# A change to a kernel

A Trainium2 kernel in raw Bass. Each change is traced through the code before it is run; then its result is given, and at the end why.

## The inputs

From the reference program:

~~~python
kernel_name = 'mk_adj_ffn_d1_adj_r2_80bec1'
~~~

The reference program's inputs, by name, type and shape:

~~~text
x: float32 [2048, 512]
adj: float32 [2048, 2048]
L0_gnn_adj_scaling_factor: float32 []
L0_gnn_weight: float32 [512, 512]
L0_gnn_wgt_alpha: float32 []
L0_gnn_act_alpha: float32 []
L0_gnn_act_alpha2: float32 []
L0_ffn_Wr: float32 [512, 16]
L0_ffn_br: float32 [16]
L0_ffn_W1: float32 [16, 512, 512]
L0_ffn_b1: float32 [16, 512]
L0_ffn_g1: float32 [16, 512]
L0_ffn_be1: float32 [16, 512]
L0_ffn_W2: float32 [16, 512, 512]
L0_ffn_b2: float32 [16, 512]
~~~

## The kernel

This version passes the check below. Parts that the changes do not touch are left out, as marked.

~~~python
from contextlib import ExitStack
import numpy as np
import concourse.bass as bass
from concourse import mybir
ALU = mybir.AluOpType
ACT = mybir.ActivationFunctionType
F32 = mybir.dt.float32
F32R = mybir.dt.float32r
I32 = mybir.dt.int32
AX_X = mybir.AxisListType.X
P = 128
N = 2048
D = 512
E = 16
T = N // P
C = D // P
# ... lines 17 to 22 left out
assert SURE + BLOCKS * 4 == SLOTS // 2 - 2
# ... lines 24 to 79 left out
def constants():
# ... lines 81 to 95 left out
    ahead = (mine == 1) * (page == 0)
    before = (np.arange(E)[None, None, :] < mine[:, :, None]) * ~ahead[:, :, None]
    own = np.arange(E)[None, None, :] == mine[:, :, None]
    sums = np.concatenate([before, own, np.ones((P, 1, E))], 1)
    more = np.concatenate([(mine == 0) * (page > 0) + ahead + page, np.zeros((P, 3))], 1)
    put("plan_mask", np.concatenate([sums, more[:, :, None]], 2).reshape(P, 5 * (E + 1)) / P)
    put("page", (p % PAGES)[:, None])
    put("least", P * np.where(np.arange(E) < 2, 2, 1)[None, :])
    put("first_row", (p == 0)[:, None])
    begin = page == np.where(mine < 2, 1, 0)
    starts = begin * (mine > 0) * (mine < E - 1)
    put("word_of", np.concatenate([mine - (E - 1) + E * starts, mine - (E - 1), begin + ahead - 1], 1))
# ... lines 108 to 113 left out
class Chain:
    def __init__(self, eng, sem):
        self.eng, self.sem = eng, sem
# ... lines 117 to 127 left out
    def leave(self, trips):
        assert self.n == self.per, (self.n, self.per)
        self.base, self.n, self.i = self.base + trips * self.per, 0, None
def gnn_moe_program(nc, x, adj_steps, gnn_w, scalars, wr, br, w1, b1, g1, be1, w2, b2, consts, xn_rows, bias_dram, out):
    with ExitStack() as ctx:
        usable = nc.sbuf_usable_end
        first = (nc.sbuf_base + 31) // 32 * 32
        where = [first]
        def place(name, shape, dt):
            size = int(np.prod(shape[1:])) * 4
            t = nc.alloc_sbuf_tensor_at(name, shape, dt, offset=where[0])
            where[0] += (size + 31) // 32 * 32
            assert where[0] <= usable, (name, where[0], usable)
            return t
        def sem(name):
            return ctx.enter_context(nc.semaphore(name))
        k_sb = place("k_sb", [P, CONSTS], F32)
        sc = place("sc", [P, 4], F32)
        g1_sb = place("g1_sb", [P, E * C], F32)
        be1_sb = place("be1_sb", [P, E * C], F32)
        br_sb = place("br_sb", [P, E], F32)
        wr_sb = place("wr_sb", [P, C * E], F32)
# ... lines 150 to 157 stand in the diff
        x_st = place("x_st", [P, 2, 6], F32)
        x_pow = place("x_pow", [P, T], F32)
        mv = place("mv", [P, T, 2], F32)
        rstd = place("rstd", [P, T, 2], F32)
        tok_i = place("tok_i", [P, TAB], I32)
        scat_i = place("scat_i", [P, TAB], I32)
        gate = place("gate", [P, TAB + 1], F32)
        top = place("top", [P, T, 8], F32)
        mask = place("mask", [P, TOP, T, E], F32)
        chosen = place("chosen", [P, T, E], F32R)
        so_far = place("so_far", [P, T + 1, E], F32R)
        cand = place("cand", [P, TOP * TQ * E], F32)
        low = place("low", [P, TOP, TQ], F32)
        placed = place("placed", [P, 2, TOP, TQ], F32)
        where_f = place("where_f", [P, 2, 2, TOP, TQ], F32)
        gates = place("gates", [P, 4, T], F32)
        dense = place("dense", [P, T, E], F32)
        scratch = place("scratch", [P, T, E], F32)
        tri_r = place("tri_r", [P, P], F32R)
        ones_r = place("ones_r", [P, P], F32R)
        ident_r = place("ident_r", [P, P], F32R)
        first_r = place("first_r", [P, E], F32R)
        tab_rows = place("tab_rows", [P, 2 * E * PAGES], F32R)
        tab_sb = place("tab_sb", [P, 2, P], F32)
        word_r = place("word_r", [P, 2 * 3], F32R)
        fields = place("fields", [P, 3 * TAB], F32)
        words_f = place("words_f", [P, SLOTS // 2], F32)
        sel = place("sel", [P, 2, TAB], F32R)
        dumps = place("dumps", [P, TAB], F32)
        pages_f = place("pages_f", [P, 2, E + 1], F32)
        picks = place("picks", [P, 5, E + 1], F32)
        pl = place("pl", [P, 16], F32)
        used_i = place("used_i", [P, 1], I32)
# ... lines 191 to 202 stand in the diff
        xq_lo = place("xq_lo", [P, 2, D], F32R)
        w_int = place("w_int", [P, C * D], F32R)
        gw_raw = place("gw_raw", [P, C * D], F32)
        relu_sb = place("relu_sb", [P, 2, D], F32)
        x_at = where[0]
        x_sb = place("x_sb", [P, T, D], F32)
        xg_at = where[0]
        xn = place("xn", [P, 2, D], F32)
        xn_t = place("xn_t", [P, 2, D], F32)
        b_raw = place("b_raw", [P, D], F32)
        end_gnn = where[0]
        bias_row1 = place("bias_row1", [P, 4 * D], F32R)
        bias_rows2 = place("bias_rows2", [P, 4 * D], F32)
        e_xg = place("e_xg", [P, ROW], F32)
        e_h_hat = e_xg[:, 0:D]
        e_gate = place("e_gate", [P, 1], F32)
        e_small = place("e_small", [P, 16], F32)
        e_tok = place("e_tok", [P, 4], I32)
        where[0] = end_gnn - D * 4
        e_g = place("e_g", [P, D], F32)
        e_y = e_g[:, :]
        where[0] = xg_at
# ... lines 225 to 230 stand in the diff
        where[0] = end_fixed
        xt_hi = place("xt_hi", [P, 2, D], F32R)
        xt_lo = place("xt_lo", [P, 2, D], F32R)
        h_hat = place("h_hat", [P, 2, D], F32)
        g_sb = place("g_sb", [P, 2, D], F32)
        gt_hi = place("gt_hi", [P, 2, D], F32R)
        gt_lo = place("gt_lo", [P, 2, D], F32R)
        y_sb = place("y_sb", [P, 2, D], F32)
        idx_s = place("idx_s", [P, 3], I32)
        h_stats = place("h_stats", [P, 2, 6], F32)
        h_mv = place("h_mv", [P, 2, 2], F32)
        h_rs = place("h_rs", [P, 2, 4], F32)
        assert where[0] <= end_sup
        where[0] = raw_at
        hit_row0 = place("hit_row0", [P, 2 * TQ, P], F32R)
# ... lines 246 to 255 stand in the diff
                w_split[:, bass.ds((e & 1) * (4 * C * D) + at, D)]
        def w_parts(n, low, e, first=0, count=C):
            at = PART_AT[n][low] * (C * D) + first * D
            return w_split[:, e % 2 * (4 * C * D) + at:e % 2 * (4 * C * D) + at + count * D] if isinstance(e, int) else \
                w_split[:, bass.ds((e & 1) * (4 * C * D) + at, count * D)]
        ps = ctx.enter_context(nc.psum_tensor("ps", [P, 8, D], F32))
        def const(name):
            a, b = COLS[name]
            return k_sb[:, a:b]
        consts_in = sem("consts_in")
        tables_in = sem("tables_in")
        scalars_in = sem("scalars_in")
        small_in = sem("small_in")
        gw_in = [sem(f"gw_in{h}") for h in range(2)]
        x_in = [sem(f"x_in{i}") for i in range(len(X_LOADS))]
        adj_in = [sem(f"adj_in{i}") for i in range(2)]
        dve_own = sem("dve_own")
        pool_own = sem("pool_own")
        pool_turn = sem("pool_turn")
        dve_turn = sem("dve_turn")
        sp_turn = sem("sp_turn")
# ... lines 277 to 305 left out
        bias_ok = sem("bias_ok")
        bias_out = sem("bias_out")
        gate_d = sem("gate_d")
        exp_ok = sem("exp_ok")
        gate_parts = sem("gate_parts")
        dense_ok = sem("dense_ok")
        gates_out = sem("gates_out")
        picked = sem("picked")
        ranks = sem("ranks")
        placed_ok = sem("placed_ok")
        hits_ok = sem("hits_ok")
        rows_hit = sem("rows_hit")
        last_rows_hit = sem("last_rows_hit")
        rounded = sem("rounded")
        tab_rows_ok = sem("tab_rows_ok")
        table_mm = sem("table_mm")
        tab_ok = sem("tab_ok")
        sel_ok = sem("sel_ok")
        compact_mm = sem("compact_mm")
        words_mm = sem("words_mm")
# ... lines 326 to 331 stand in the diff
        gathered = [sem(f"gathered{i}") for i in range(2)]
        first_in = [sem(f"first_in{i}") for i in range(2)]
        x_tp = sem("x_tp")
        x_hi_ok = sem("x_hi_ok")
        x_lo_ok = sem("x_lo_ok")
        idx_ok = sem("idx_ok")
        rows_ok = sem("rows_ok")
        mm1 = sem("mm1")
        h_var = sem("h_var")
        h_rstd = sem("h_rstd")
        h_hat_ok = sem("h_hat_ok")
        h_tp = sem("h_tp")
        gelu_ok = sem("gelu_ok")
        g_hi_ok = sem("g_hi_ok")
        g_lo_ok = sem("g_lo_ok")
        mm2 = sem("mm2")
        y_ok = sem("y_ok")
        y_cleared = sem("y_cleared")
        y_seeded = sem("y_seeded")
        scattered = [sem(f"scattered{i}") for i in range(2)]
# ... lines 352 to 396 left out
        def load_plan(eng, j):
            return eng.value_load(plan[0:1, bass.ds(j, 1)], min_val=0, max_val=2 ** 24 - 1)
        def load_begins(eng, j):
            return eng.value_load(begins[0:1, bass.ds(j, 1)], min_val=0, max_val=3)
# ... lines 401 to 405 left out
        def _(sp):
            sp.dma_start(sc[:, :], scalars).then_inc(scalars_in, 16)
            for h in range(2):
                at = slice(h * 2 * D, (h + 1) * 2 * D)
                sp.dma_start(gw_raw[:, at], gnn_w[:, at]).then_inc(gw_in[h], 16)
            sp.dma_start(k_sb[:, 0:FIRST_CONSTS], consts[:, 0:FIRST_CONSTS]).then_inc(consts_in, 16)
            def load_x(i):
                t0, n = X_LOADS[i]
                sp.dma_start(x_sb[:, t0:t0 + n, :].rearrange("p t d -> p (t d)"),
                             x[:, t0 * D:(t0 + n) * D]).then_inc(x_in[i], 16)
            def load_adj(n):
                return sp.dma_start(adj_raw[:, n % 2, :], adj_steps[n * P:(n + 1) * P, :]).then_inc(adj_in[n % 2], 16)
            def give_gates(b):
                t0, n = GATED[b]
                sp.wait_ge(dense_ok, b + 1)
                sp.dma_start(xn_rows[t0 * P:(t0 + n) * P, D:ROW].rearrange("(t p) e -> p t e", p=P),
                             dense[:, t0:t0 + n, :]).then_inc(gates_out, 16)
            load_x(0)
            load_x(1)
            load_x(2)
            load_adj(0)
            sp.dma_start(k_sb[:, FIRST_CONSTS:CONSTS], consts[:, FIRST_CONSTS:CONSTS]).then_inc(tables_in, 16)
            load_x(3)
            load_adj(1)
            load_x(4)
            w_dram = (w1, w2)
            HALF = C * D // 2
            def load_half(n, h, at, par):
                sp.dma_start(w_raw[:, n, par, h * HALF:(h + 1) * HALF],
# ... lines 435 to 451 stand in the diff
                    sp.dma_start(bias_dram[:, h, :], half[0:E, :].bitcast(F32)).then_inc(bias_out, 16)
            def first_weights(i):
                n, e, h = i // 2 % 2, i // 4, i % 2
                if e and not h:
                    sp.wait_ge(raw_in[n], 32)
                load_half(n, h, slice(e * P, (e + 1) * P), e)
            def first_biases():
# ... lines 459 to 465 stand in the diff
                sp.wait_ge(adj_lo_ok, n - 1)
                load_adj(n)
                w = n - STEPS
                if 0 <= w < 6:
                    first_weights(w)
                if w == BIAS_OUT_IN:
                    store_biases()
                if w == BIAS_IN:
                    first_biases()
                if w == 14:
                    give_gates(0)
                if w == 19:
                    give_gates(1)
# ... lines 479 to 501 stand in the diff
            pool.dma_start(g1_sb[:, :], g1).then_inc(small_in, 16)
            pool.dma_start(be1_sb[:, :], be1).then_inc(small_in, 16)
            pool.dma_start(br_sb[:, :], br).then_inc(small_in, 16)
            pool.dma_start(wr_sb[:, :], wr).then_inc(small_in, 16)
            neg_half = const("neg_half")
            own.link(pool.memset(b_raw[:, :], 0.0))
            pool.dma_start(b_raw[0:E, :], b1).then_inc(bias_in, 16)
            pool.wait_ge(consts_in, 16)
            def x_scale(t):
                pool.wait_ge(x_var, t + 1)
                own.link(pool.tensor_tensor(x_pow[:, t:t + 1], x_pow[:, t:t + 1], neg_half, ALU.pow))
                pool.tensor_scalar(rstd[:, t, :], rstd[:, t, :], x_pow[:, t:t + 1], None, ALU.mult).then_inc(x_rstd, 1)
            def w_scale():
                pool.wait_ge(w_var, 1)
                own.link(pool.tensor_tensor(small[:, 13:14], small[:, 12:13], neg_half, ALU.pow))
                pool.tensor_scalar(small[:, 20:22], small[:, 20:22], small[:, 13:14], None, ALU.mult).then_inc(w_rstd, 1)
            x_scale(0)
            w_scale()
            for t in range(1, T):
                x_scale(t)
                if t == AHEAD + 1:
                    pool.memset(bias_row1[:, :].bitcast(F32), 0.0).then_inc(bias_zero, 1)
# ... lines 524 to 541 left out
            def dense_gates(b):
                t0, n = GATED[b]
                tiles = slice(t0, t0 + n)
# ... lines 545 to 550 left out
            def last_gates():
                t0, n = GATED[3]
                tiles = slice(t0, t0 + n)
# ... lines 554 to 557 left out
            def row_hits(b, first, last):
                pool.wait_ge(placed_ok, b + 1)
                if not b:
                    pool.wait_ge(split_lo[0], 1)
# ... lines 562 to 570 left out
            def early_gather():
# ... lines 572 to 575 left out
                pool.indirect_dma_start(e_xg[:, :], None, xn_rows[0:EARLY_TILES * P, :],
                                        bass.IndirectOffsetOnAxis(ap=e_tok[:, 0:1], axis=0)).then_inc(e_in, 16)
                pool.indirect_dma_start(xg0[:, :], None, xn_rows[0:EARLY_TILES * P, :],
                                        bass.IndirectOffsetOnAxis(ap=e_tok[:, 1:2], axis=0)).then_inc(first_in[0], 16)
# ... lines 580 to 584 left out
            def early_scatter():
                pool.wait_ge(e_y_ok, 1)
                pool.indirect_dma_start(
                    out, bass.IndirectOffsetOnAxis(ap=e_tok[:, 2:3], axis=0),
# ... lines 589 to 605 left out
            def gather(s):
                to, landed = {1: (xg1[:, :], first_in), 4: (e_xg[:, :], first_in)}.get(s, (xg[:, s % 2, :], gathered))
                return pool.indirect_dma_start(
                    to, None, xn_rows,
                    bass.IndirectOffsetOnAxis(ap=tok_i[:, s:s + 1], axis=0)).then_inc(landed[s % 2], 16)
# ... lines 611 to 628 left out
            def add_rows(at, par):
                pool.sem_inc(pool_turn, 1)
                pool.indirect_dma_start(
                    out, bass.IndirectOffsetOnAxis(ap=at, axis=0),
# ... lines 633 to 664 left out
            pool.tensor_copy(idx_s[:, :], scat_i[:, bass.ds(rest * 2 + 1, 3)]).then_inc(idx_ok, 1)
# ... lines 666 to 672 left out
        def _(act):
            def hi_step(par, arrived, before):
# ... lines 675 to 677 left out
                act.activation(adj_hi[:, par, :], adj_raw[:, par, :], ACT.Copy, scale=small[:, 0:1]).then_inc(adj_hi_ok, 1)
            def scale_x(t):
# ... lines 680 to 682 left out
                act.activation(xq[:, t % 2, :], x_sb[:, t, :], ACT.Identity, scale=rstd[:, t, 0:1],
                               bias=rstd[:, t, 1:2]).then_inc(x_scaled, 1)
            def scale_w(c):
                act.activation(gw_raw[:, c * D:(c + 1) * D], gw_raw[:, c * D:(c + 1) * D], ACT.Identity,
                               scale=small[:, 20:21], bias=small[:, 21:22]).then_inc(w_scaled, 1)
            def g_hi(t, par):
                act.wait_ge(xq_t, t + 1)
                act.activation(xq_hi[:, par, :], side_bank(par), ACT.Copy, bias=-MAGIC).then_inc(xq_hi_ok, 1)
# ... lines 691 to 695 left out
            def norm_xn(t):
# ... lines 697 to 700 left out
                act.activation(xn[:, t % 2, :], x_sb[:, t, :], ACT.Identity, scale=rstd[:, t, 0:1],
                               bias=rstd[:, t, 1:2]).then_inc(xn_ok, 1)
# ... lines 703 to 709 left out
            def finish_t(t):
                act.wait_ge(xn_tp, t + 1)
                act.activation(xn_t[:, t % 2, :], norm_bank(t), ACT.Copy).then_inc(xn_t_ok, 1)
            scale_x(0)
            act.wait_ge(w_rstd, 1)
            scale_w(1)
            scale_x(1)
            g_hi(0, 0)
            scale_w(2)
            scale_w(3)
            g_hi(1, 1)
            scale_x(2)
            scale_x(3)
            for m in range(STEPS):
                for t in (2 * m, 2 * m + 1):
                    g_relu(t, t % 2)
                    if t + 2 < T:
                        g_hi(t + 2, t % 2)
                    if t + 4 < T:
                        scale_x(t + 4)
                    if t == 2 * m + 1:
                        hi_step(m % 2, 16 * (m // 2 + 1), None if m < 2 else m - 1)
            act.wait_ge(tables_in, 16)
            def gate_exp(b):
                t0, n = BATCHES[b]
# ... lines 735 to 741 stand in the diff
                act.activation(w_parts(n, 0, e), w_raw[:, n, e, :], ACT.Copy).then_inc(split_hi[n], 1)
            def early_x_hi():
                act.wait_ge(e_x_tp, 1)
                act.activation(e_x_hi[:, :], e_x_ps, ACT.Copy).then_inc(e_x_hi_ok, 1)
                act.activation(e_gate[:, :], e_xg[:, D:D + 1], ACT.Copy)
            def early_h_hat():
                act.wait_ge(e_rstd, 1)
# ... lines 749 to 755 stand in the diff
                act.wait_ge(e_h_tp, 1)
                for c in range(C):
                    ins = act.activation(e_g[:, c * P:(c + 1) * P], e_h_t_ps[:, c * P:(c + 1) * P], ACT.Gelu,
                                         scale=g1_sb[:, c:c + 1], bias=be1_sb[:, c:c + 1])
                ins.then_inc(e_gelu_ok, 1)
                act.wait_ge(e_gelu_ok, 1)
                act.activation(e_g_hi[:, :], e_g[:, :], ACT.Copy).then_inc(e_g_hi_ok, 1)
            def early_gated():
                act.wait_ge(e_mm2, 1)
                act.activation(e_y, e_y_ps, ACT.Copy, scale=e_gate[:, 0:1]).then_inc(e_y_ok, 1)
            for w in range(WINDOWS):
                n = STEPS + w
                hi_step(n % 2, 16 * (n // 2 + 1), n - 1)
                if w == 4:
                    finish_t(2)
                for t in range(T):
                    if normed_in(t) == w:
                        norm_xn(t)
                        store_xn(t)
                for t in range(T):
                    if copied_in(t) == w and t != 2:
# ... lines 777 to 784 left out
            def slot_x_hi(s, par):
                act.wait_ge(x_tp, s + 1)
                act.activation(xt_hi[:, par, :], xt_ps(par), ACT.Copy).then_inc(x_hi_ok, 1)
            def slot_gate(s, par, e):
                rows = {0: xg0, 1: xg1, 4: e_xg}.get(s, xg[:, par, :]) if isinstance(s, int) else xg[:, par, :]
                act.activation(gate[:, s + 1:s + 2] if isinstance(s, int) else gate[:, bass.ds(s + 1, 1)],
                               rows[:, bass.ds(e + D, 1)], ACT.Copy).then_inc(gate_ok, 1)
# ... lines 792 to 794 left out
            finish_t(T - 2)
            act.wait_ge(small_in, 64)
            act.wait_ge(last_xn_ok, 1)
            store_xn(T - 1)
            finish_t(T - 1)
            early_seed()
            early_h_hat()
            slot_x_hi(0, 0)
            slot_gate(0, 0, 1)
            gate_exp(4)
            act.preload_act_table(ACT.Gelu)
            early_gelu()
            act.wait_ge(table_mm, 4)
            act.activation(tab_rows[:, :], table_ps, ACT.Copy).then_inc(tab_rows_ok, 1)
            act.wait_ge(table_mm, len(BATCHES))
            act.activation(tab_sb[:, :, :], table_t_ps, ACT.Copy).then_inc(tab_ok, 1)
            early_hi(1, 1)
            def gated(n, par, landed):
                act.wait_ge(mm2, n + 1)
                act.wait_ge(scattered[par], landed)
# ... lines 815 to 824 stand in the diff
            rest = act.value_load(pairs[0:1, 0:1], min_val=E // 2 - 2, max_val=SLOTS // 2 - 2)
            slot_x_hi(1, 1)
            slot_gate(1, 1, expert_in(word, 1))
            def slot_gelu(s, par, e):
                act.wait_ge(h_tp, s + 1)
                for c in range(C):
                    ins = act.activation(g_sb[:, par, c * P:(c + 1) * P], ht_ps(par)[:, c * P:(c + 1) * P],
                                         ACT.Gelu, scale=g1_sb[:, bass.ds(e * C + c, 1)],
                                         bias=be1_sb[:, bass.ds(e * C + c, 1)])
                ins.then_inc(gelu_ok, 1)
# ... lines 835 to 841 stand in the diff
                e_s, e_a = expert_in(word, par), expert_in(word, par + 2)
                slot_seed(s, par, e_s)
                slot_gelu(s, par, e_s)
                if not last:
                    slot_x_hi(s + 3, 1 - par)
                    slot_gate(s + 3, 1 - par, expert_in(word, par + 3))
                gated(s - 1, 1 - par, landed)
                if not last:
                    split_next(0, e_a, starts_in(word, par + 2))
                split_next(1, e_s, starts_in(word, par))
            act.sem_inc(y_ok, 2)
            act.wait_ge(y_cleared, 2)
            slot_seed(0, 0, expert_in(word, 0))
            slot_gelu(0, 0, expert_in(word, 0))
            slot_x_hi(2, 0)
            slot_gate(2, 0, expert_in(word, 2))
            slot_x_hi(3, 1)
            slot_gate(3, 1, expert_in(word, 3))
            split_next(0, expert_in(word, 2), starts_in(word, 2))
            split_next(1, expert_in(word, 0), starts_in(word, 0))
# ... lines 862 to 866 left out
            with act.Fori(1, SURE + 1) as j:
                act_pair(j)
            with act.Fori(0, BLOCKS) as b:
                with act.If(b * 4 < rest - SURE):
                    with act.Fori(0, 4) as i:
# ... lines 872 to 881 left out
            act.sem_inc(all_landed, 1)
        @block.vector
        def _(dve):
# ... lines 885 to 920 left out
            def round_w(c):
                at = slice(c * D, (c + 1) * D)
# ... lines 923 to 941 left out
            def lo_step(par, n):
                dve.wait_ge(adj_hi_ok, n)
                dve.scalar_tensor_tensor(adj_lo[:, par, :], adj_raw[:, par, :], small[:, 0:1], adj_hi[:, par, :].bitcast(F32),
# ... lines 945 to 997 left out
            def pick(b):
                t0, n = BATCHES[b]
                tiles = slice(t0, t0 + n)
# ... lines 1001 to 1013 left out
            def choose(b):
                t0, n = BATCHES[b]
                tiles = slice(t0, t0 + n)
# ... lines 1017 to 1028 left out
            def gate_values(b):
                t0, n = BATCHES[b]
                tiles = slice(t0, t0 + n)
# ... lines 1032 to 1086 left out
            def early_lo(e, n, c):
                dve.wait_ge(split_hi[n], e + 1)
# ... lines 1089 to 1091 left out
                ins = dve.tensor_tensor(w_part(n, 1, e, c), w_raw[:, n, e, c * D:(c + 1) * D], w_part(n, 0, e, c).bitcast(F32),
                                        ALU.subtract)
                if c == C - 1:
                    ins.then_inc(split_lo[n], 1)
# ... lines 1096 to 1146 left out
            def slot_stats(s, par):
                dve.wait_ge(mm1, s + 1)
                link(dve.bn_stats(h_stats[:, par, :], h_ps(par)))
                dve.sem_inc(dve_turn, 1)
# ... lines 1151 to 1177 left out
            for h in range(2):
                ins = dve.tensor_scalar(sel[:, h, :], const("iota_slot_1"), pl[:, h:h + 1], pl[:, 6 + h:7 + h],
                                        ALU.is_equal, ALU.mult)
            ins.then_inc(sel_ok, 1)
            slot_x_lo(0, 0)
            dve.wait_ge(compact_mm, 1)
            dve.tensor_scalar(tok_i[:, :], compact_ps, -1.0, 0.0, ALU.add, ALU.max).then_inc(tok_ok, 1)
            link(dve.tensor_scalar(dumps[:, :], compact_ps, 0.0, const("dump_row_1"), ALU.is_equal, ALU.mult))
            dve.scalar_tensor_tensor(scat_i[:, :], compact_ps, -1.0, dumps[:, :], ALU.add, ALU.add)
            link(dve.tensor_scalar(used_i[:, :], pl[:, 4:5], 4.0, None, ALU.subtract))
            dve.tensor_scalar(pairs[:, :], used_i[:, :], 1, None, ALU.arith_shift_right)
            early_g_lo()
            slot_stats(0, 0)
            dve.wait_ge(words_mm, 1)
            link(dve.tensor_scalar(fields[:, :], words_ps, 1.0, None, ALU.add))
            def field(kind, i):
                at = kind * TAB + i
                return fields[:, at:at + SLOTS].rearrange("p (n two) -> p n two", two=2)[:, :, 0]
            dve.scalar_tensor_tensor(begins[:, :], field(2, 1), 2.0, field(2, 0), ALU.mult, ALU.add)
            link(dve.scalar_tensor_tensor(words_f[:, :], field(1, 4), 2.0 ** FIELD, field(0, 3), ALU.mult, ALU.add))
            for i in (2, 1, 0):
# ... lines 1199 to 1207 stand in the diff
                    dve.wait_ge(split_hi[n], e + 2)
                    split_half(n, e, 0)
                    split_half(n, e, 1).then_inc(split_lo[n], 1)
            def split_around_h_hat(s, par, e, start):
                with dve.If(start == 1):
                    dve.wait_ge(split_hi[0], e + 2)
                    split_half(0, e, 0)
                slot_h_hat(s, par)
                with dve.If(start == 1):
                    split_half(0, e, 1).then_inc(split_lo[0], 1)
            def slot_h_hat(s, par):
                dve.wait_ge(h_rstd, s + 1)
                dve.tensor_scalar(h_hat[:, par, :], h_ps(par), h_mv[:, par, 0:1], h_rs[:, par, 0:1], ALU.subtract, ALU.mult
                                  ).then_inc(h_hat_ok, 1)
            def slot_g_lo(s, par):
                dve.wait_ge(g_hi_ok, s + 1)
                dve.tensor_tensor(gt_lo[:, par, :], g_sb[:, par, :], gt_hi[:, par, :].bitcast(F32),
                                  ALU.subtract).then_inc(g_lo_ok, 1)
            def slot(s, par, word, earlier):
                slot_g_lo(s, par)
                split_next(1, expert_in(earlier, 1 - par), starts_in(earlier, 1 - par))
# ... lines 1229 to 1258 left out
            with dve.Fori(1, SURE + 1) as j:
                dve_pair(j)
            with dve.Fori(0, BLOCKS) as b:
                with dve.If(b * 4 < rest - SURE):
                    with dve.Fori(0, 4) as i:
# ... lines 1264 to 1272 left out
        def _(pe):
# ... lines 1274 to 1301 left out
            def step(m, par, n, first=False, last=False):
                for part, made in ((adj_hi, adj_hi_ok), (adj_lo, adj_lo_ok)):
                    pe.wait_ge(made, n)
                    for k in range(2):
                        for i in range(TQ):
                            ins = pe.matmul(acc_bank(i), part[:, par, k * D + i * P:k * D + (i + 1) * P],
                                            sup_flat[:, bass.ds((m * 2 + k) * D, D)],
                                            start=first and k == 0 and part is adj_hi,
                                            stop=last and k == 1 and part is adj_lo)
                ins.then_inc(adj_mm, 1)
            def half_step(hs):
# ... lines 1313 to 1317 left out
                part, made = ((adj_hi, adj_hi_ok), (adj_lo, adj_lo_ok))[half]
# ... lines 1319 to 1324 left out
            pe.sem_inc(adj_mm, 1)
# ... lines 1326 to 1392 left out
                pe.wait_ge(last_rows_hit, 1)
                for h in range(2):
                    for j in range(2 * n):
                        ins = pe.matmul(table_t_ps[:, h, :], val[:, j, h * P:(h + 1) * P], row[:, j, :],
                                        start=False, stop=j == 2 * n - 1)
                ins.then_inc(table_mm, 1)
            def early_rows():
                pe.wait_ge(e_in, 16)
                pe.wait_ge(xn_t_ok, T - 3)
                for c in range(C):
                    ins = pe.transpose(e_x_ps[:, c * P:(c + 1) * P], e_xg[:, c * P:(c + 1) * P], ident)
                ins.then_inc(e_x_tp, 1)
            def bias_product(dst, row):
                pe.matmul(dst, two_rows[:, :], bias_row1[:, row], start=True, stop=False)
            def clear_y(par):
                pe.matmul(y_ps(par), ident_r[:, :], tab_rows[:, :], start=True, stop=True).then_inc(y_cleared, 1)
            def early_part(dst, act_part, n, low, last=False):
                for c in range(C):
                    ins = pe.matmul(dst, act_part[:, c * P:(c + 1) * P], w_part(n, low, 0, c),
                                    start=False, stop=last and c == C - 1, skip_group_check=n == 1)
# ... lines 1413 to 1419 stand in the diff
                bias_product(e_h_ps, slice(0, D))
                early_part(e_h_ps, e_x_hi, 0, 0)
                pe.wait_ge(split_lo[0], 1)
                early_part(e_h_ps, e_x_hi, 0, 1)
                pe.wait_ge(e_x_lo_ok, 1)
                early_part(e_h_ps, e_x_lo, 0, 0, last=True).then_inc(e_mm1, 1)
            def early_hidden():
                pe.wait_ge(e_h_hat_ok, 1)
                pe.wait_ge(logits_ok, T)
                for c in range(C):
                    ins = pe.transpose(e_h_t_ps[:, c * P:(c + 1) * P], e_h_hat[:, c * P:(c + 1) * P], ident)
# ... lines 1431 to 1437 stand in the diff
            def early_layer_2_lo():
                pe.wait_ge(split_lo[1], 1)
                early_part(e_y_ps, e_g_hi, 1, 1)
            def early_layer_2_end():
                pe.wait_ge(e_g_lo_ok, 1)
                early_part(e_y_ps, e_g_lo, 1, 0, last=True).then_inc(e_mm2, 1)
            def rows_t(s, par, landed):
                rows, rows_in = xg[:, par, :], gathered
                if isinstance(s, int) and s < 2:
                    rows, rows_in = (xg0, xg1)[s], first_in
                if isinstance(s, int) and s == 4:
                    rows, rows_in = e_xg, first_in
                pe.wait_ge(rows_in[par], landed)
                for c in range(C):
                    ins = pe.transpose(xt_ps(par)[:, c * P:(c + 1) * P], rows[:, c * P:(c + 1) * P], ident)
                ins.then_inc(x_tp, 1)
            def first_part(act_part, low, last=False):
                for c in range(C):
                    ins = pe.matmul(h_ps(0), act_part[:, 0, c * P:(c + 1) * P], w_part(0, low, 1, c),
                                    start=False, stop=last and c == C - 1)
                return ins
            def first_layer_1():
                pe.wait_ge(split_hi[0], 2)
                pe.wait_ge(x_hi_ok, 1)
                bias_product(h_ps(0), slice(D, 2 * D))
                first_part(xt_hi, 0)
            def first_layer_1_lo():
                pe.wait_ge(split_lo[0], 2)
# ... lines 1466 to 1504 left out
            turned_rows()
            last_table()
            pe.wait_ge(tab_ok, 1)
            pe.wait_ge(sel_ok, 1)
            pe.wait_ge(xn_t_ok, T)
            for h in range(2):
                ins = pe.matmul(compact_ps, tab_sb[:, h, :], sel[:, h, :].bitcast(F32), start=h == 0, stop=h == 1)
            ins.then_inc(compact_mm, 1)
            first_layer_1_end()
            for kind in range(3):
                for h in range(2):
                    col = 2 * kind + h
                    ins = pe.matmul(words_ps[:, kind * TAB:(kind + 1) * TAB], word_r[:, col:col + 1].to_broadcast([P, P]),
                                    sel[:, h, :], start=h == 0, stop=h == 1)
            ins.then_inc(words_mm, 1)
            early_layer_2_lo()
            early_layer_2_end()
            clear_y(0)
            def layer(dst, n, s, par, e, act_hi, hi_ok, act_lo, lo_ok, done):
                pe.wait_ge(split_hi[n], e + 1)
# ... lines 1525 to 1530 stand in the diff
                    pe.matmul(dst, act_hi[:, par, c * P:(c + 1) * P], w_part(n, 0, e, c), start=False, stop=False,
                              skip_group_check=n == 1)
                pe.wait_ge(lo_ok, s + 1)
                for c in range(C):
                    pe.matmul(dst, act_lo[:, par, c * P:(c + 1) * P], w_part(n, 0, e, c), start=False, stop=False,
                              skip_group_check=n == 1)
                pe.wait_ge(split_lo[n], e + 1)
                for c in range(C):
                    ins = pe.matmul(dst, act_hi[:, par, c * P:(c + 1) * P], w_part(n, 1, e, c), start=False, stop=c == C - 1,
                                    skip_group_check=n == 1)
                ins.then_inc(done, 1)
            def layer_1(s, par, e):
                layer(h_ps(par), 0, s, par, e, xt_hi, x_hi_ok, xt_lo, x_lo_ok, mm1)
            def layer_2(s, par, e):
                layer(y_ps(par), 1, s, par, e, gt_hi, g_hi_ok, gt_lo, g_lo_ok, mm2)
            def hidden_t(s, par):
                if isinstance(s, int) and s == 1:
                    pe.wait_ge(e_y_ok, 1)
                pe.wait_ge(h_hat_ok, s + 1)
                for c in range(C):
# ... lines 1551 to 1577 left out
            with pe.Fori(1, SURE + 1) as j:
                pe_pair(j)
            with pe.Fori(0, BLOCKS) as b:
                with pe.If(b * 4 < rest - SURE):
                    with pe.Fori(0, 4) as i:
# ... lines 1583 to 1591 left out
def kernel(x, adj, L0_gnn_adj_scaling_factor, L0_gnn_weight, L0_gnn_wgt_alpha, L0_gnn_act_alpha, L0_gnn_act_alpha2,
# ... lines 1593 to 1609 left out
    ins = {
# ... lines 1611 to 1621 left out
        "b2": np.repeat(np.asarray(L0_ffn_b2), P, axis=0),
# ... lines 1623 to 1628 left out
    bias_dram = nc.dram_tensor("bias_dram", [E, 2, D], F32, kind="Internal").ap()
    out = nc.dram_tensor("out", [_OUT_ROWS, D], F32, kind="ExternalOutput").ap()
    gnn_moe_program(nc, xn_rows=xn_rows, bias_dram=bias_dram, out=out, **aps)
    r = run_bass_kernel_spmd(nc, [{f"in_{n}": a for n, a in ins.items()}], core_ids=[0])
    return r.results[0]["out"][:N]
~~~

## The check

Each version is built for the chip and then run in the instruction-level simulator with its race detector on. The run must end, and the outputs must be finite and agree with the reference within bounds. A version can fail by a data race, a semaphore race, a deadlock, NaN or inf, wrong values, a read of memory that it has not written, or a refusal by the build. The simulator fills memory that was never written with NaN and refuses most reads of bytes that still belong to an earlier tile. The race detector takes semaphore waits and drains, with what follows from them, as order. Queue order serves between TensorE's matmuls and transposes, except in the row-tile case below; on another engine it does not order a compute instruction's write after an earlier compute instruction's read, whatever the distance. It also counts as data races, when nothing orders them, two engines on one PSUM bank and 32-partition quadrant, reads included; two matmuls from different row tiles of one tiling mode into one bank and quadrant; and two Pool instructions in which different Q7 cores both read or both write the same 16 partitions, the cores being counted from each operand's start partition. A wait on an engine's compute instruction covers its earlier compute instructions. Most reads of SBUF or PSUM bytes last written under another tensor's name are refused, padding included.

## Change 1, to the kernel above

~~~diff
--- before.py
+++ after.py
@@ -150,8 +150,6 @@
         bias_hi = place("bias_hi", [P, D], F32R)
         bias_lo = place("bias_lo", [P, D], F32R)
         two_rows = place("two_rows", [P, P], F32R)
-        raw_at = where[0]
-        w_raw = place("w_raw", [P, 2, 2, C * D], F32)
         logits = place("logits", [P, T, E], F32)
         small = place("small", [P, 64], F32)
         stats = place("stats", [P, 4, 6], F32)
@@ -191,12 +189,15 @@
         plan = place("plan", [P, SLOTS // 2], I32)
         begins = place("begins", [P, SLOTS // 2], I32)
         pairs = place("pairs", [P, 1], I32)
+        raw_at = where[0]
+        w_raw = place("w_raw", [P, 2, 2, C * D], F32)
+        adj_at = where[0]
+        adj_raw = place("adj_raw", [P, 2, 2 * D], F32)
+        adj_hi = place("adj_hi", [P, 2, 2 * D], F32R)
+        adj_lo = place("adj_lo", [P, 2, 2 * D], F32R)
         end_fixed = where[0]
         sup = place("sup", [P, T, D], F32R)
         end_sup = where[0]
-        adj_raw = place("adj_raw", [P, 2, 2 * D], F32)
-        adj_hi = place("adj_hi", [P, 2, 2 * D], F32R)
-        adj_lo = place("adj_lo", [P, 2, 2 * D], F32R)
         w_at = where[0]
         xq = place("xq", [P, 2, D], F32)
         xq_hi = place("xq_hi", [P, 2, D], F32R)
@@ -225,6 +226,11 @@
         xg = place("xg", [P, 2, ROW], F32)
         xg1 = place("xg1", [P, ROW], F32)
         assert where[0] <= end_gnn - D * 4
+        where[0] = raw_at
+        w_ring = place("w_ring", [P, 6 * C * D], F32)
+        assert where[0] <= end_fixed
+        def raw_from(n, e):
+            return (e & 3) * (C * D) + 2 * C * D if n else (e & 1) * (C * D)
         where[0] = w_at
         w_split = place("w_split", [P, 2 * 4 * C * D], F32R)
         assert where[0] == xg_at and x_at == w_at + 4 * C * D * 4
@@ -246,10 +252,10 @@
         xg0 = place("xg0", [P, ROW], F32)
         where[0] = raw_at + 3 * C * D * 4
         hit_sets = [(place("hit_val0", [P, 2 * TQ, E * PAGES], F32R), hit_row0)]
-        where[0] = end_sup
+        where[0] = adj_at
         for i in (1, 2):
             hit_sets.append((place(f"hit_val{i}", [P, 2 * TQ, E * PAGES], F32R), place(f"hit_row{i}", [P, 2 * TQ, P], F32R)))
-        assert where[0] <= w_at
+        assert where[0] <= end_fixed
         def w_part(n, low, e, c):
             at = PART_AT[n][low] * (C * D) + c * D
             return w_split[:, e % 2 * (4 * C * D) + at:e % 2 * (4 * C * D) + at + D] if isinstance(e, int) else \
@@ -326,6 +332,7 @@
         tok_ok = sem("tok_ok")
         table_ok = sem("table_ok")
         gate_ok = sem("gate_ok")
+        bias_got = [sem(f"bias{n}_got") for n in (1, 2)]
         raw_in = [sem(f"raw{n}_in") for n in (1, 2)]
         split_hi = [sem(f"split{n}_hi") for n in (1, 2)]
         split_lo = [sem(f"split{n}_lo") for n in (1, 2)]
@@ -435,17 +442,13 @@
                              w_dram[n][at, h * HALF:(h + 1) * HALF]).then_inc(raw_in[n], 16)
             def load_bias(n, e, at, ring):
                 if n:
-                    sp.dma_start(bias_rows2[:, ring], b2[at, :]).then_inc(raw_in[1], 16)
+                    sp.dma_start(bias_rows2[:, ring], b2[at, :]).then_inc(bias_got[1], 16)
                 else:
-                    sp.dma_start(bias_row1[0:2, ring].bitcast(F32), bias_dram[e]).then_inc(raw_in[0], 16)
-            def load_layer(n, e, at, par, ring):
-                load_bias(n, e, at, ring)
+                    sp.dma_start(bias_row1[0:2, ring].bitcast(F32), bias_dram[e]).then_inc(bias_got[0], 16)
+            def load_weights(n, e, at):
                 for h in range(2):
-                    load_half(n, h, at, par)
-            def load_static(n, e):
-                sp.wait_ge(raw_in[n], e * 48)
-                sp.wait_ge(split_lo[n], e - 1)
-                load_layer(n, e, slice(e * P, (e + 1) * P), e % 2, slice(e % 4 * D, (e % 4 + 1) * D))
+                    sp.dma_start(w_ring[:, bass.ds(raw_from(n, e) + h * HALF, HALF)], w_dram[n][at, h * HALF:(h + 1) * HALF]
+                                 ).then_inc(raw_in[n], 16)
             def store_biases():
                 sp.wait_ge(bias_ok, 1)
                 for h, half in enumerate((bias_hi, bias_lo)):
@@ -459,7 +462,6 @@
                 sp.wait_ge(bias_out, 32)
                 sp.wait_ge(bias_zero, 1)
                 for n in range(2):
-                    sp.wait_ge(raw_in[n], 64 - 32 * n)
                     for e in range(2):
                         load_bias(n, e, slice(e * P, (e + 1) * P), slice(e * D, (e + 1) * D))
             for n in range(2, STEPS + WINDOWS):
@@ -479,23 +481,41 @@
             sp.wait_ge(gates_out, 32)
             give_gates(2)
             sp.wait_ge(table_mm, 3)
-            sp.wait_ge(raw_in[1], 64)
+            sp.wait_ge(raw_in[1], 32)
             for i in (6, 7):
                 first_weights(i)
             give_gates(3)
             sp.wait_ge(x_tp, 2)
             sp.wait_ge(gate_ok, 1)
-            load_static(0, 2)
-            with sp.Fori(1, E // 2 - 1) as j:
-                for n, ahead in ((1, 0), (0, 1), (1, 1), (0, 2)):
-                    sp.wait_ge(raw_in[n], j * 96 + 48 * ahead)
+            def weights(n, e, at):
+                sp.wait_ge(raw_in[n], e * 32)
+                sp.sem_inc(sp_turn, 1)
+                if not (isinstance(e, int) and n and e < 4):
+                    sp.wait_ge(split_lo[n], e - 3 if n else e - 1)
                     sp.sem_inc(sp_turn, 1)
-                    sp.wait_ge(split_lo[n], j * 2 + (ahead - 1))
-                    sp.sem_inc(sp_turn, 1)
-                    load_layer(n, bass.ds(j * 2 + ahead, 1), bass.ds(j * 2 * P + ahead * P, P), ahead % 2,
-                               bass.ds(((j * 2 + ahead) & 3) * D, D))
-            for n, e in ((1, E - 2), (0, E - 1), (1, E - 1)):
-                load_static(n, e)
+                load_weights(n, e, at)
+            def bias(n, e, index, at, ring):
+                sp.wait_ge(bias_got[n], e * 16)
+                sp.sem_inc(sp_turn, 1)
+                sp.wait_ge(split_lo[n], e - 1)
+                sp.sem_inc(sp_turn, 1)
+                load_bias(n, index, at, ring)
+            def rows_of(e):
+                return slice(e * P, (e + 1) * P)
+            def ring_of(e):
+                return slice(e % 4 * D, (e % 4 + 1) * D)
+            weights(0, 2, rows_of(2))
+            bias(0, 2, 2, rows_of(2), ring_of(2))
+            weights(1, 2, rows_of(2))
+            weights(1, 3, rows_of(3))
+            with sp.Fori(3, E - 1) as e:
+                weights(0, e, bass.ds(e * P, P))
+                bias(0, e, bass.ds(e, 1), bass.ds(e * P, P), bass.ds((e & 3) * D, D))
+                weights(1, e + 1, bass.ds(e * P + P, P))
+                bias(1, e - 1, bass.ds(e - 1, 1), bass.ds(e * P - P, P), bass.ds(((e - 1) & 3) * D, D))
+            weights(0, E - 1, rows_of(E - 1))
+            for n, e in ((0, E - 1), (1, E - 2), (1, E - 1)):
+                bias(n, e, e, rows_of(e), ring_of(e))
         @block.gpsimd
         def _(pool):
             own = Chain(pool, pool_own)
@@ -735,7 +755,7 @@
                 act.wait_ge(gate_d, b + 1)
                 act.activation(gates[:, 1, t0:t0 + n], gates[:, 0, t0:t0 + n], ACT.Exp).then_inc(exp_ok, 1)
             def early_hi(e, n):
-                act.wait_ge(raw_in[n], 32 * (e + 1) + 32 * (e and n))
+                act.wait_ge(raw_in[n], 32 * (e + 1))
                 if e:
                     for i in range(2):
                         act.wait_ge(mid_out[i], 32 * (2 if n == 0 else 6))
@@ -749,7 +769,7 @@
                 act.activation(e_h_hat, e_h_ps, ACT.Identity, scale=e_small[:, 9:10], bias=e_small[:, 10:11]
                                ).then_inc(e_h_hat_ok, 1)
             def early_seed():
-                act.wait_ge(raw_in[1], 64)
+                act.wait_ge(bias_got[1], 32)
                 act.wait_ge(acc_read, T)
                 act.activation(e_y_ps, bias_rows2[:, 0:D], ACT.Copy).then_inc(e_seeded, 1)
             def early_gelu():
@@ -815,10 +835,8 @@
                 act.activation(y_sb[:, par, :], y_ps(par), ACT.Copy, scale=gate[:, bass.ds(n + 1, 1)]).then_inc(y_ok, 1)
             def split_next(n, e, start):
                 with act.If(start == 1):
-                    at = bass.ds(((e + 1) & 1) * (C * D), C * D)
-                    act.wait_ge(raw_in[n], e * 48 + 96)
-                    act.activation(w_parts(n, 0, e + 1), w_raw[:, n, :, :].rearrange("p a n -> p (a n)")[:, at],
-                                   ACT.Copy).then_inc(split_hi[n], 1)
+                    act.wait_ge(raw_in[n], e * 32 + 64)
+                    act.activation(w_parts(n, 0, e + 1), w_ring[:, bass.ds(raw_from(n, e + 1), C * D)], ACT.Copy).then_inc(split_hi[n], 1)
             early_gated()
             act.wait_ge(table_ok, 1)
             word = load_plan(act, 0)
@@ -835,7 +853,7 @@
                 act.wait_ge(gelu_ok, s + 1)
                 act.activation(gt_hi[:, par, :], g_sb[:, par, :], ACT.Copy).then_inc(g_hi_ok, 1)
             def slot_seed(s, par, e):
-                act.wait_ge(raw_in[1], e * 48 + 48)
+                act.wait_ge(bias_got[1], e * 16 + 16)
                 act.wait_ge(y_ok, s + 1)
                 act.activation(y_ps(par), bias_rows2[:, bass.ds((e & 3) * D, D)], ACT.Copy).then_inc(y_seeded, 1)
             def slot(s, par, word, landed, last=False):
@@ -1199,9 +1217,8 @@
                 link(dve.scalar_tensor_tensor(words_f[:, :], words_f[:, :], 2.0 ** FIELD, field(0, i), ALU.mult, ALU.add))
             dve.tensor_scalar(plan[:, :], words_f[:, :], float(NO_WORD), None, ALU.add).then_inc(table_ok, 1)
             def split_half(n, e, h):
-                at = bass.ds(((e + 1) & 1) * (C * D) + h * (C * D // 2), C * D // 2)
                 return dve.tensor_tensor(w_parts(n, 1, e + 1, 2 * h, 2),
-                                         w_raw[:, n, :, :].rearrange("p a n -> p (a n)")[:, at],
+                                         w_ring[:, bass.ds(raw_from(n, e + 1) + h * (C * D // 2), C * D // 2)],
                                          w_parts(n, 0, e + 1, 2 * h, 2).bitcast(F32), ALU.subtract)
             def split_next(n, e, start):
                 with dve.If(start == 1):
@@ -1413,7 +1430,7 @@
                 return ins
             def early_layer_1():
                 pe.wait_ge(split_hi[0], 1)
-                pe.wait_ge(raw_in[0], 96)
+                pe.wait_ge(bias_got[0], 32)
                 pe.wait_ge(rows_ok, 1)
                 pe.wait_ge(e_x_hi_ok, 1)
                 pe.wait_ge(acc_read, T - 1)
@@ -1431,7 +1448,6 @@
                 ins.then_inc(e_h_tp, 1)
             def early_layer_2():
                 pe.wait_ge(split_hi[1], 1)
-                pe.wait_ge(raw_in[1], 64)
                 pe.wait_ge(e_g_hi_ok, 1)
                 pe.wait_ge(e_seeded, 1)
                 early_part(e_y_ps, e_g_hi, 1, 0)
@@ -1525,6 +1541,7 @@
                 if n:
                     pe.wait_ge(y_seeded, s + 1)
                 else:
+                    pe.wait_ge(bias_got[0], e * 16 + 16)
                     bias_product(dst, bass.ds((e & 3) * D, D))
                 pe.wait_ge(hi_ok, s + 1)
                 for c in range(C):
~~~

### Trace

1. The diff, hunk by hunk.
 - Placement: `w_raw` moves behind `pairs`. `adj_raw`, `adj_hi` and `adj_lo` move in front of `sup`, with `adj_at` as their start.
 - `w_ring` [P, 6*C*D] is laid from `raw_at`; `raw_from(n, e)` gives its slots.
 - Hit sets 1 and 2 start at `adj_at`, no longer `end_sup`.
 - New semaphores `bias_got[0..1]`. Bias DMAs count there, so `raw_in` counts weights only.
 - SP: `load_layer` and `load_static` go; `weights`, `bias` and a loop over e = 3..14 come. `first_biases` loses a wait, and one wait goes from 64 to 32.
 - ACT: new thresholds in `early_hi`, `early_seed`, `split_next`, `slot_seed`. ACT and DVE read `w_ring`.
 - PE: `early_layer_1` waits for `bias_got[0]`, `early_layer_2` drops a wait, `layer` gains one.

2. Space. C*D = 2048 floats, 8 KiB. `w_raw` is 32 KiB and the three adj tensors are 8 KiB each, so `raw_at` to `end_fixed` is 56 KiB. `w_ring` is 48 KiB, covering `w_raw`, `adj_raw` and `adj_hi`. `end_sup` now equals `w_at`; from there xq, xq_hi, xq_lo, w_int, gw_raw and relu_sb take 4+4+4+8+8+4 = 32 KiB, so the assert on `x_at` still holds. The total has not grown. The slot tiles from `end_fixed` still lie over `sup`.

3. Slots. For n = 0, `(e & 1) * (C * D)` gives slots 0 and 1, the bytes of `w_raw[:, 0, :]`. For n = 1, `(e & 3) * (C * D) + 2 * C * D` gives slots 2 to 5: experts 0 and 1 match `w_raw[:, 1, 0]` and `w_raw[:, 1, 1]`, expert 2 is `adj_raw`, expert 3 is `adj_hi`. The largest end is 5*2048 + 2048 = 12288, the size of the ring. The conditional expression covers the whole sum, so n = 0 gets no offset.

4. Is a byte read under a wrong name? `first_weights` writes experts 0 and 1 as `w_raw`, and `early_hi`/`early_lo` read `w_raw`. `split_next` reads `w_ring` for e + 1 only when start is 1, and `starts = begin * (mine > 0) * (mine < E - 1)` limits e to 1..14, so experts 2..15. All of these are written by `load_weights` as `w_ring`. The names agree.

5. Counts on `raw_in`. Each expert gives two halves of 16, so 32. ACT for expert e + 1 waits `e * 32 + 64`: e = 1 waits 96, experts 0, 1 and 2 landed; e = 7 waits 288 = 9*32; e = 14 waits 512 = 16*32. `early_hi` waits 32 or 64. Can increments of a later load fill an earlier wait? `weights` starts with `sp.wait_ge(raw_in[n], e * 32)`, so expert e is issued only when all earlier halves have landed. The Trainium skill's page on DMA warns of two transfers in flight on one semaphore; here every wait asks for the full total of both halves. For experts 2 to 15 closed by that line; before expert 1's halves stands the wait of 32 in `first_weights`.

6. Counts on `bias_got`. `first_biases` issues experts 0 and 1 on each semaphore without a wait between, so 16 alone would be ambiguous. The first waits are `pe.wait_ge(bias_got[0], 32)` and `act.wait_ge(bias_got[1], 32)`, both full. A later slot of expert 0 waits 16 on an engine that has already seen 32. `bias` waits `e * 16` before each further load: expert 2 waits 32, expert 15 waits 240. No ambiguous wait is left. The wait dropped in `early_layer_2` is covered by `e_seeded`, which ACT raises after its wait on 32; `first_layer_1` comes after `early_layer_1` on PE.

7. Overwriting slots 0 and 1. `weights(0, e)` waits `split_lo[0]` at e - 1, and experts 0..e-2 give e - 1 increments, so the occupant e - 2 has been split. The DVE increment follows its wait on `split_hi`, so ACT's read is covered too. Slot 0 also held `hit_row0` and `xg0`; `sp.wait_ge(x_tp, 2)` and `sp.wait_ge(gate_ok, 1)` still stand before `weights(0, 2)`.

8. Overwriting slots 2 to 5, recycled case. For e >= 4 the wait is `e - 3`: e = 4 waits 1 (expert 0 split, slot 2), e = 5 waits 2 (expert 1, slot 3), e = 15 waits 12 (expert 11, slot 5). Exactly the occupant each time.

9. Slots 4 and 5, first use. `weights(1, 2)` and `weights(1, 3)` skip the `split_lo` wait. Do these DMAs hit live bytes of `adj_raw`, `adj_hi`, or hit sets 1 and 2? Hit set 1 is 8 KiB of val in slot 4 and, by the former layout's fit of both sets in 24 KiB, 4 KiB of row in slot 5; set 2 begins in slot 5. SP has waited `x_tp` at 2. Its second increment is `rows_t(1, 1)`, which waits `first_in[1]`, filled by `gather(1)` from `tok_i`. `tok_i` is written after `compact_mm`; compact waits `tab_ok`, and ACT copies `tab_sb` only after `table_mm` reaches `len(BATCHES)`. So every table matmul has completed before SP passes, and through PE's waits on hits so have the writers. The adj reads are older still: PE waited `adj_hi_ok` and `adj_lo_ok` of each step. Closed by the `x_tp` wait.

10. Views such as `e_x_hi` and `e_g_hi` are defined in lines left out. No printed line puts them in slots 4 or 5, so nothing can be concluded against the change from them.

11. Bias rings. Expert e goes into ring e & 3 over expert e - 4, after `split_lo[n]` reaches e - 1, meaning expert e - 2 is split. The split of e - 2 writes the `w_split` half of e - 4, hence follows use of e - 4 on PE; for n = 1 the ACT seeds of e - 4 stand before ACT's split of e - 2. The old code's threshold `j * 2 + (ahead - 1)` is the same number. New reads: `slot_seed` waits `e * 16 + 16` and `layer` waits the same before `bias_product`, so each bias has landed.

12. Coverage of the SP loop. Before it: (0,2), bias (0,2), (1,2), (1,3). e = 3: weights (0,3), bias (0,3), weights (1,4), bias (1,2). e = 8: (0,8), bias (0,8), (1,9), bias (1,7). e = 14: (0,14), bias (0,14), (1,15), bias (1,13). After: (0,15), biases (0,15), (1,14), (1,15). Nothing is missing or doubled.

13. Can SP's single order deadlock? At trip e, `weights(1, e + 1)` needs the layer 2 split of e - 3, done in the slot that starts e - 4. Before it on ACT stands a layer 1 split for the slot two ahead, at most expert e - 1, loaded on trip e - 1. `weights(0, e)` needs the layer 1 split of e - 2, done two slots ahead of expert e - 3. Earlier seeds need bias up to (1, e - 3), loaded on trip e - 2, and layer 2 weights up to e - 2, loaded on trip e - 3. In the tail, bias (1,15) needs split 13 of layer 2, done in expert 12's slot, whose look-ahead may want (0,15), already issued. No cycle.

14. Operand legality. `w_ring` as a DMA destination with a register offset matches `bias_rows2[:, ring]` in form; the ACT and DVE reads have one register offset as before, all in SBUF, 4-byte aligned. `layer` with n = 0 now has two waits before its matmul, where n = 1 has three.

15. Weighing: counts, names, coverage and recycling all agree. The riskiest new access is the DMA of layer 2's experts 2 and 3 over the adj and hit bytes without a `split_lo` wait; `sp.wait_ge(x_tp, 2)` orders it behind the last table. Left-out views are the remaining doubt. The forecast is a pass.

Verdict before the run: it passes the check (chance of passing: 84 in 100).

### Result

The version passed the check.

## Why change 1 passed

A near version failed with a data race:

~~~text
RaceCondition: Single-core race (core 0)
WRITE(w_ring_121) without proper synchronization with prior op READ(h_rs_133) which is Pool instruction #151, but this WRITE is only synchronized with Pool instructions through #149. The current op is SDMA packets on HWDGE queue of SP (qSPDynamicHW) engines 0,1,2,3,4,5,6,7,8,9,10,11,12,13,14,15 (#61 on engine 0).
Prior Instruction I-757 :  PL TensorTensor wait:S[h_var]>=1 out=[dt.float32@h_rs_133_set:[[8, 128], [1, 1]]] in=[dt.float32@h_rs_133_set+2:[[8, 128], [1, 1]], dt.float32@k_sb_49_set+256:[[1095, 128], [1, 1]]] op=AluOpType.pow  update:S[h_rstd]++1
[cut]
~~~

From that version to this one (the hunks that bear on the fault; 3 others are left out):

~~~diff
--- before.py
+++ after.py
@@ -151,6 +151,4 @@
         bias_lo = place("bias_lo", [P, D], F32R)
         two_rows = place("two_rows", [P, P], F32R)
-        raw_at = where[0]
-        w_raw = place("w_raw", [P, 2, 2, C * D], F32)
         logits = place("logits", [P, T, E], F32)
         small = place("small", [P, 64], F32)
@@ -192,10 +190,13 @@
         begins = place("begins", [P, SLOTS // 2], I32)
         pairs = place("pairs", [P, 1], I32)
+        raw_at = where[0]
+        w_raw = place("w_raw", [P, 2, 2, C * D], F32)
+        adj_at = where[0]
+        adj_raw = place("adj_raw", [P, 2, 2 * D], F32)
+        adj_hi = place("adj_hi", [P, 2, 2 * D], F32R)
+        adj_lo = place("adj_lo", [P, 2, 2 * D], F32R)
         end_fixed = where[0]
         sup = place("sup", [P, T, D], F32R)
         end_sup = where[0]
-        adj_raw = place("adj_raw", [P, 2, 2 * D], F32)
-        adj_hi = place("adj_hi", [P, 2, 2 * D], F32R)
-        adj_lo = place("adj_lo", [P, 2, 2 * D], F32R)
         w_at = where[0]
         xq = place("xq", [P, 2, D], F32)
@@ -227,9 +228,9 @@
         assert where[0] <= end_gnn - D * 4
         where[0] = raw_at
-        w_ring = place("w_ring", [P, (w_at - raw_at) // 4], F32)
-        assert where[0] == w_at
-        far = (w_at - raw_at) // 4 - 4 * C * D
+        w_ring = place("w_ring", [P, 6 * C * D], F32)
+        assert where[0] <= end_fixed
         def raw_from(n, e):
-            return ((e >> 1) & 1) * far + ((e & 1) * (C * D) + n * 2 * C * D)
+            return (e & 3) * (C * D) + 2 * C * D if n else (e & 1) * (C * D)
+        where[0] = w_at
         w_split = place("w_split", [P, 2 * 4 * C * D], F32R)
         assert where[0] == xg_at and x_at == w_at + 4 * C * D * 4
~~~

The place most easily broken is the ring's extent. The per-slot tiles are placed from `end_fixed` over `sup`, 32 KiB. Seven tiles of 4 KiB, `xt_hi` to `y_sb`, fill 28 KiB; `idx_s`, `h_stats`, `h_mv` and `h_rs` follow. All but `idx_s` stay live throughout the expert loop that refills the ring.

In the near version `w_ring` ran to `w_at`, and `far` put four of its eight 8 KiB slots in the last 32 KiB before it: the 24 KiB of adj tensors plus the last 8 KiB of `sup`. `raw_from(0, e)` for e = 2, 6, 10, 14 is exactly `far`, so the second half of such a load lands on `h_rs`, and the first half on `y_sb`. The message shows the `h_rs` overlap: `WRITE(w_ring_121)` against Pool's `READ(h_rs_133)` in I-757, the write ordered only through Pool #149, not #151. Which expert's DMA it was is not printed.

Here `w_raw`, `adj_raw`, `adj_hi` and `adj_lo` stand together before `end_fixed`, 56 KiB. `w_ring` is `6 * C * D` floats, 48 KiB, and `assert where[0] <= end_fixed` keeps it off every tile placed from `end_fixed`. The deciding rule comes from the code's addresses and the message: two uses of the same bytes, at least one of them a write, need an order, and here, between SP's loads of the ring and the slot tiles in SBUF, separate bytes need none.

On a chip. No chip run of this version is shown, and a pass in the simulator leaves that open.

The trace in hindsight. The forecast was right. Step 2 decided it, with step 3: ring 48 KiB inside 56 KiB, largest end 12288 floats, slot tiles beginning at `end_fixed`. It recorded these facts without naming the danger they remove, a ring load over `h_rs` or `y_sb`; step 15 ranked the first load over the adj and hit bytes as riskiest instead.



Step 9 relies on the unprinted call order of `rows_t` and on an unprinted wait of Pool for `tok_i` before `gather(1)`, since the printed `gather` holds no wait; step 6 on the unprinted call of `first_layer_1`; step 10 left the `e_x_hi` and `e_g_hi` views open. The pass settles these doubts for the simulator and its race detector only.

To carry over. When a load ring is widened over reused SBUF, compute each slot's byte range from its index formula and compare it with every tile still live there during refills, small tiles at the end included.
